# S4 convolution layer, low-rank experts, adapted gated MLP, shared and routed experts

A Trainium2 kernel in Tile, and a series of changes to it. Each change is traced through the code, then its result is given.

Layer 0 builds 32 convolution kernels by heads of 8, stores them padded in the DRAM tile `kpad`, reloads them as Toeplitz blocks and multiplies on TensorE, then applies gated low-rank experts. The next part runs a gated MLP with per-batch adapters in eight groups, and then, over four blocks of 512 tokens, shared experts in four slices `sw[j]`; slices 1 to 3 use a seven-product scheme in `seven`. Routing work is threaded into `shared` by hooks, and routed tokens are gathered from `zd` by indirect DMA, put through expert weights picked at run time, and stored in `yd`. PSUM banks come from three pools with 2, 2 and 4 slots, and SBUF tiles rotate by tag. Tile orders conflicting accesses to a tile by the order in which the code traces them and gives a slot back only after all accesses to its tenant.

## The inputs

The reference program's inputs, by name, type and shape:

~~~text
x: float32 [64, 32, 512]
itok_B_8_3872: int32 [64]
itok_B_2_6: int32 [64]
L0_cond_log_dt: float32 [32]
L0_cond_C: float32 [32, 64, 2]
L0_cond_log_A_real: float32 [32, 64]
L0_cond_A_imag: float32 [32, 64]
L0_cond_D: float32 [32]
L0_ffn_weight: float32 [512, 512]
L0_ffn_lora_A: float32 [8, 512, 16]
L0_ffn_lora_B: float32 [8, 16, 512]
L0_ffn_gw1: float32 [32, 512]
L0_ffn_gb1: float32 [32]
L0_ffn_ln_gamma: float32 [32]
L0_ffn_ln_beta: float32 [32]
L0_ffn_gw2: float32 [8, 32]
L0_ffn_gb2: float32 [8]
L1_cond_W_gate: float32 [1376, 512]
L1_cond_W_up: float32 [1376, 512]
L1_cond_W_down: float32 [512, 1376]
L1_cond_A_gate: float32 [1, 16, 16, 512]
L1_cond_B_gate: float32 [1, 16, 1376, 16]
L1_cond_A_up: float32 [1, 16, 16, 512]
L1_cond_B_up: float32 [1, 16, 1376, 16]
L1_cond_A_down: float32 [1, 16, 16, 1376]
L1_cond_B_down: float32 [1, 16, 512, 16]
L1_ffn_gate_w: float32 [16, 512]
L1_ffn_w_gate_up: float32 [16, 256, 512]
L1_ffn_w_down: float32 [16, 512, 128]
L1_ffn_shared_w_gate_up: float32 [1024, 512]
L1_ffn_shared_w_down: float32 [512, 512]
~~~

## The kernel

This version passes the check below. Parts that the changes do not touch are left out, as marked.

~~~python
from contextlib import ExitStack
import numpy as np
import concourse.bass as bass
import concourse.tile as tile
from concourse import mybir
from concourse._compat import with_exitstack
F32 = mybir.dt.float32
I32 = mybir.dt.int32
AF = mybir.ActivationFunctionType
ALU = mybir.AluOpType
AX = mybir.AxisListType
PSUM = bass.MemoryType.PSUM
DRAM = bass.MemoryType.DRAM
P = 128
B, H, L = 64, 32, 512
NS = 64
TB, NTB = 512, 4
HB = TB // B
NC = L // P
NT = B * H // P
E0, R0, G0 = 8, 16, 32
CAP = int(3.0 * B * H / E0)
F, NF = 1376, 11
E1 = 16
QC = P // 4
NS1 = 4
NTE = 47
NTU = 42
NA, NB = 16, 32
NQ = NA + NB
KW = 640
SLOT = 1536
GB = 8
NG, TG = B // GB, GB * H
HG = GB // 2
RK = 16
TW = HG * RK // 2
DW = L // 2 + 2 * TW
FP = NF * P
BW = L // 2
NJ = (NF + 1) // 2
NQ_A = NC + NJ
AW = 2 * RK * NQ_A
TWO_PI_HI = 6.28125
TWO_PI_LO = 2.0 * np.pi - 6.28125
LN2_HI = 0.693145751953125
LN2_LO = np.log(2.0) - 0.693145751953125
MAGIC = 12582912.0
EDGE = 3.1415925
C_ID, C_ONE, C_POS, C_L, C_R = 0, 128, 256, 304, 308
C_SGN, C_B1, C_B2, C_IOTA = 310, 311, 315, 319
C_OWN = 335
C_HALF = 339
NCONST = 355
D_UP, D_COL, D_TOK = 0, 128, 256
NDISP = 272
# ... lines 57 to 85 left out
def kernel_body(ctx: ExitStack, tc: tile.TileContext, a: dict, out: bass.AP):
# ... lines 87 to 89 left out
    const = ctx.enter_context(tc.tile_pool(name="const", bufs=1))
    keep = ctx.enter_context(tc.tile_pool(name="keep", bufs=1, side="right"))
    dram = ctx.enter_context(tc.tile_pool(name="dram", bufs=1, space=DRAM))
    ps_mm = ctx.enter_context(tc.tile_pool(name="ps_mm", bufs=2, space=PSUM))
    ps_td = ctx.enter_context(tc.tile_pool(name="ps_td", bufs=2, space=PSUM))
    ps_acc = ctx.enter_context(tc.tile_pool(name="ps_acc", bufs=4, space=PSUM))
    def bank(pool, name):
        return pool.tile([P, TB], F32, tag="bank", name=name)
    def over(x, n):
        return x.unsqueeze(2).to_broadcast([x.shape[0], x.shape[1], n])
    def rows(x, n):
        return x.unsqueeze(1).to_broadcast([x.shape[0], n, x.shape[1]])
    first = ExitStack()
    wl0 = first.enter_context(tc.tile_pool(name="wl0", bufs=1))
    cst = const.tile([P, NCONST], F32, name="cst")
    s4 = wl0.tile([P, 5, H], F32, name="s4")
    nc.sync.dma_start(s4, a["s4"])
    nc.sync.dma_start(cst, a["cst"])
    dsk = wl0.tile([1, H], F32, name="dsk")
    nc.gpsimd.dma_start(dsk, a["dskip"])
    ints = wl0.tile([P, 2, B], I32, name="ints")
    nc.gpsimd.dma_start(ints[:, 0, :], a["length"].partition_broadcast(P))
    nc.gpsimd.dma_start(ints[:, 1, :], a["lora_idx"].partition_broadcast(P))
    row0 = wl0.tile([P, 3 * G0 + E0], F32, name="row0")
    nc.gpsimd.dma_start(row0, a["row0"].partition_broadcast(P))
    gw2 = wl0.tile([G0, E0], F32, name="gw2")
    nc.gpsimd.dma_start(gw2, a["gw2"])
    ag = wl0.tile([P, NC, G0 + P], F32, name="ag")
    nc.gpsimd.dma_start(ag, a["ag"])
    gw = const.tile([P, NC, QC], F32, name="gw")
    nc.gpsimd.dma_start(gw, a["gw"])
    ident = cst[:, C_ID : C_ID + P]
    ones = cst[:, C_ONE : C_ONE + P]
    def col(i):
        return cst[:, i : i + 1]
    def top2(v, oh, best, low, pool):
        t, n = v.shape[1], v.shape[2]
        iota = rows(cst[:, C_IOTA : C_IOTA + n], t)
        at = pool.tile([P, t], F32, tag="top_at", name="top_at")
        cand = pool.tile([P, t, n], F32, tag="top_cand", name="top_cand")
        rest = pool.tile([P, t, n], F32, tag="top_rest", name="top_rest")
# ... lines 131 to 140 left out
    xall = keep.tile([P, NC, H, B], F32, name="xall")
# ... lines 142 to 144 left out
    w0 = wl0.tile([P, NC + 1, L], F32, name="w0")
    nc.sync.dma_start(w0, a["w0"])
    kpad = dram.tile([H, KW], F32, name="kpad")
    intf = wl0.tile([P, 2, B], F32, name="intf")
    mlen = wl0.tile([P, NC, B], F32, name="mlen")
# ... lines 150 to 153 left out
    wcond = cond.enter_context(tc.tile_pool(name="wcond", bufs=1, side="right"))
    lora = cond.enter_context(tc.tile_pool(name="lora", bufs=2, side="right"))
    stream = cond.enter_context(tc.tile_pool(name="stream", bufs=4, side="right"))
    sums_d = dram.tile([NF, P, 4 * BW], F32, name="sums_d")
    shared_d = dram.tile([P, 3 * BW], F32, name="shared_d")
    blocks = {}
    def fetch(n):
        g, j = divmod(n, NF)
        blocks[n] = stream.tile([P, 7 * BW], F32, tag="w", name=f"w_{n}")
        if g == 0:
            nc.sync.dma_start(blocks[n][:, 0 : 4 * BW], a["cw"][j])
        else:
            nc.sync.dma_start(blocks[n][:, 0 : 3 * BW], a["cw"][j][:, 0 : 3 * BW])
            nc.sync.dma_start(blocks[n][:, 3 * BW :], sums_d[j])
    def block(n, i):
        return blocks[n][:, i * BW : (i + 1) * BW]
    def combine(n):
        a11, a12, a22, a21, s2, s3, s4 = (block(n, i) for i in range(7))
        tt(s3, a11, a21, ALU.subtract)
        tt(a21, a21, a22, ALU.add)
        tt(s2, a21, a11, ALU.subtract)
        tt(s4, a12, s2, ALU.subtract)
        (nc.gpsimd if n < 2 else nc.sync).dma_start(sums_d[n], blocks[n][:, 3 * BW :])
    wn = wcond.tile([P, NF, 2, DW], F32, name="wn")
    room = [
        [lora.tile([P, 2 * FP], F32, tag="wb", name="kgen"), 2 * FP],
        [lora.tile([P, 2, NC, P], F32, tag="wr", name="kgen_more", bufs=1).rearrange("p k c t -> p (k c t)"), NC * 2 * P],
    ]
    def small(n=H):
        part = next(r for r in room if r[1] >= n)
        part[1] -= n
        return part[0][:, part[1] : part[1] + n]
    def by_head(n, k):
        return small(n * k).rearrange("p (n k) -> p n k", k=k)
    zero = small(P - 1)[:H]
    nc.gpsimd.memset(zero, 0.0)
    nc.gpsimd.dma_start(kpad[:, 0 : P - 1], zero)
    def run(*streams):
        while streams:
            streams = [x for x in streams if next(x, run) is not run]
    def exp_parts(x, n):
# ... lines 195 to 205 left out
        return m, s.bitcast(F32)
    def sine(o, theta, k, at):
        if at is None:
            yield ts(k, theta, 1.0 / (2 * np.pi), MAGIC, ALU.mult, ALU.add)
            yield ts(k, k, MAGIC, None, ALU.subtract)
        else:
            yield ts(k, theta, 1.0 / (2 * np.pi), col(at + 1), ALU.mult, ALU.add)
            yield ts(k, k, MAGIC, MAGIC, ALU.add, ALU.subtract)
        yield stt(o, k, -TWO_PI_HI, theta, ALU.mult, ALU.add)
        yield stt(o, k, -TWO_PI_LO, o, ALU.mult, ALU.add)
        if at is None:
            yield ts(o, o, -EDGE, EDGE, ALU.max, ALU.min)
            nc.scalar.activation(o, o, AF.Sin)
        else:
            yield ts(o, o, col(at + 2), col(at + 3), ALU.max, ALU.min)
            nc.scalar.activation(o, o, AF.Sin, bias=col(at))
    a_im, c_both = s4[:, 2, :], s4[:, 3:5, :]
    start = small(1)
# ... lines 224 to 226 left out
    def exponential(o, x):
        m, s = yield from exp_parts(x, H)
        yield stt(o, m, 1.0, s, ALU.add, ALU.mult)
    run(exponential(dt, s4[:, 0, :]), exponential(a_re, s4[:, 1, :]))
    im, nre = small(), small()
    tt(im, a_im, dt, ALU.mult)
    stt(nre, a_re, -1.0, dt, ALU.mult, ALU.mult)
    pos = cst[:, C_POS : C_POS + NQ]
    dec, th, kk, sn1 = (by_head(HB, NQ) for _ in range(4))
    kk2, sn2 = by_head(HB, NA), by_head(HB, NA)
    th3, k3, sn3 = (by_head(2, H) for _ in range(3))
    ksb = by_head(HB, NB)
    p_re, q_im = small(), small()
    class Kernels:
        def __init__(self, q):
            self.q, self.hs = q, slice(q * HB, (q + 1) * HB)
        def decays(self):
            tt(dec, over(nre[:, self.hs], NQ), rows(pos, HB), ALU.mult)
            nc.scalar.activation(dec, dec, AF.Exp)
        def angles(self):
            yield tt(th, over(im[:, self.hs], NQ), rows(pos, HB), ALU.mult)
            yield from sine(sn1, th, kk, C_B1)
        def more_angles(self):
            yield from sine(sn2, th[:, :, 0:NA], kk2, C_B2)
        def weighed(self):
            hs, self.wk = self.hs, kk2
            yield tt(sn1[:, :, NA:NQ], sn1[:, :, NA:NQ], dec[:, :, NA:NQ], ALU.mult)
            yield tt(self.wk, sn1[:, :, 0:NA], over(p_re[:, hs], NA), ALU.mult)
            yield tt(sn2, sn2, over(q_im[:, hs], NA), ALU.mult)
            yield tt(self.wk, self.wk, sn2, ALU.add)
            yield tt(self.wk, self.wk, dec[:, :, 0:NA], ALU.mult)
        def products(self):
            self.kp = bank(ps_td, f"kp_{self.q}")
            for i in range(HB):
                mm(self.kp[:NA, i * NB : (i + 1) * NB], self.wk[:, i, :], sn1[:, i, NA:NQ], start=True, stop=True)
        def to_memory(self):
            hs = self.hs
            nc.vector.tensor_copy(ksb[:NA], self.kp[:NA, 0 : HB * NB].rearrange("a (h b) -> a h b", b=NB))
            tt(ksb[0:1, :, 0], ksb[0:1, :, 0], dsk[:, hs], ALU.add)
            to = kpad[hs, P - 1 : P - 1 + L].rearrange("h (a b) -> a h b", b=NB)
            nc.scalar.dma_start(to, ksb[:NA])
        def steps(self):
            yield self.decays()
            yield from self.angles()
            yield from self.more_angles()
            yield from self.weighed()
    early = Kernels(0)
    rden, t0, t1 = small(), small(), small()
    def angles():
        yield early.decays()
        yield nc.vector.tensor_copy(th3[:, 0, :], im)
        yield ts(th3[:, 1, :], im, 0.5, None, ALU.mult)
        yield from sine(sn3, th3, k3, None)
        yield from early.angles()
        yield from early.more_angles()
        yield tt(t0, a_re, a_re, ALU.mult)
        yield tt(t1, a_im, a_im, ALU.mult)
        yield tt(t0, t0, t1, ALU.add)
        yield nc.vector.reciprocal(rden, t0)
        yield ts(rden, rden, 2.0, None, ALU.mult)
    def product(out, x, re, im, sign=1):
        yield tt(by_re, x, rows(re, 2), ALU.mult)
        yield tt(by_im, x, rows(im, 2), ALU.mult)
        parts = by_re[:, 0, :], by_im[:, 1, :]
        yield tt(out[0], *parts[::sign], ALU.subtract)
        yield tt(out[1], by_re[:, 1, :], by_im[:, 0, :], ALU.add)
    v, by_re, by_im = (by_head(2, H) for _ in range(3))
    def coefficients():
        m, s = yield from exp_parts(nre, H)
        e1, cm1, n_re, n_im, w0, w1 = (small() for _ in range(6))
        yield tt(e1, m, s, ALU.mult)
# ... lines 298 to 301 left out
        yield tt(n_re, n_re, cm1, ALU.add)
        yield from product((v[:, 0, :], v[:, 1, :]), c_both, n_re, n_im)
        yield from product((w0, w1), v, a_re, a_im, -1)
        yield stt(p_re, w0, col(C_SGN), rden, ALU.mult, ALU.mult)
        yield tt(q_im, w1, rden, ALU.mult)
    run(angles(), coefficients())
    run(early.weighed())
    early.products()
    nc.vector.tensor_copy(intf, ints)
    early.to_memory()
    for _ in range(5):
        mm(bank(ps_mm, "unread"), ident, xT[0][:, 0, :], start=True, stop=True)
    for j in range(NC):
        ts(mlen[:, j, :], intf[:, 0, :], col(C_L + j), None, ALU.is_gt)
    row_a, row_b = const.tile([P, B], I32, name="row_a"), const.tile([P, 3, NG], I32, name="row_b")
    own = wl0.tile([P, 3, NG], I32, name="own")
    rows_f = wl0.tile([P, B + 3 * NG], F32, name="rows_f")
    nc.gpsimd.dma_start(own, a["lora_own"])
    def table_rows():
        ts(rows_f[:, 0:B], intf[:, 1, :], float(P), col(C_L), ALU.mult, ALU.add)
        nc.vector.tensor_copy(row_a, rows_f[:, 0:B])
        nc.vector.tensor_copy(rows_f[:, B:], own.rearrange("p k g -> p (k g)"))
        up, down = rows_f[:, B : B + 2 * NG], rows_f[:, B + 2 * NG :]
        ts(up, up, float(RK), col(C_R), ALU.mult, ALU.add)
        ts(down, down, float(RK), col(C_R + 1), ALU.mult, ALU.add)
        nc.vector.tensor_copy(row_b.rearrange("p k g -> p (k g)"), rows_f[:, B:])
    class Adapters:
        def __init__(self, g):
            self.g, self.step = g, 0
            self.wa = lora.tile([P, GB, AW], F32, tag="wa", name=f"wa_{g}", bufs=1)
            self.wb = lora.tile([P, 2 * FP], F32, tag="wb", name=f"wb_{g}")
            self.wd = lora.tile([P, L], F32, tag="wd", name=f"wd_{g}")
        def rows(self, n):
            g = self.g
            for i in range(self.step, min(self.step + n, GB + 3)):
                if i < GB:
                    at = bass.IndirectOffsetOnAxis(ap=row_a[:, g * GB + i : g * GB + i + 1], axis=0)
                    to, src = self.wa[:, i, :], a["la"]
                else:
                    k = i - GB
                    at = bass.IndirectOffsetOnAxis(ap=row_b[:, k, g : g + 1], axis=0)
                    to, src = self.wd, a["ld"]
                    if k < 2:
                        to, src = self.wb[:, k * FP : (k + 1) * FP], a["lb"]
                nc.vector.memset(to[:, 0:1], 0.0)
                nc.gpsimd.indirect_dma_start(to, None, src, at)
            self.step += n
        def all(self):
            return self.wa.rearrange("p b (i q) -> p b i q", q=NQ_A), self.wb, self.wd
    def columns(g, j):
        lo = j // NJ * RK
        src = got[g][0][:, :, lo : lo + RK, NC + j % NJ].rearrange("p (h s b) r -> p s h b r", h=2, s=2)
        for half in range(2):
            at = half * (TW + L // 2)
            to = wn[:, j, :, at : at + TW].rearrange("p s (b r) -> p s b r", r=RK)
            nc.vector.tensor_copy(to, src[:, :, half])
    def gathered_down(g):
        wr = lora.tile([P, 2, NC, P], F32, tag="wr", name=f"wr_{g}", bufs=1)
# ... lines 360 to 365 left out
    x1d = dram.tile([NTB, P, NC, TB], F32, name="x1d")
    yd = dram.tile([NTE * P, L], F32, name="yd")
    with tc.tile_pool(name="l0", bufs=1) as l0, tc.tile_pool(name="l0b", bufs=2) as l0b:
        hg = l0.tile([P, NT, G0], F32, name="hg")
        none = l0.tile([P, P], F32, name="none")
        tmp = [l0.tile([P, 4, P], F32, name=f"tmp_{tb}") for tb in range(NTB)]
        mu, var, rstd, nw = (l0.tile([P, NT], F32, name=x) for x in ("mu", "var", "rstd", "nw"))
        gates = l0.tile([P, NT, E0], F32, name="gates_sb")
        oh, best = l0.tile([P, 2, NT, E0], F32, name="oh0"), l0.tile([P, 2, NT], F32, name="best0")
        sg = l0.tile([P, 2, NT], F32, name="sg0")
        cn = bank(ps_acc, "counts")
        def convolved(tb, hl, yT):
            h = tb * HB + hl
            if h % 2 == 0:
                g = l0b.tile([P, 2, L], F32, tag="g", name=f"g_{h}", bufs=3)
                for i, n in ((0, 1), (1, 1)) if h == 0 else ((0, 2),):
                    src = kpad.offset + (h + i) * KW
                    src = bass.AP(tensor=kpad.tensor, offset=src, ap=[[1, P], [KW, n], [1, L]])
                    load = nc.sync.dma_start(g[:, i : i + n, :], src)
                if hl == HB - 2 and tb > 0:
                    with tc.issue_after(load.ins):
                        for n in ((0, 1), (2, 3), ())[tb - 1]:
                            fetch(n)
                        for j in range((tb - 1) * 4, min(tb * 4, NF)):
                            nc.sync.dma_start(wn[:, j, :, TW : TW + L // 2], a["cn"][j])
                if h == HB - 2:
                    with tc.issue_after(load.ins):
                        for later in range(1, NTB):
                            nc.sync.dma_start(xT[later], a["xT"][later])
                toeplitz.append(g)
            g = toeplitz[-1]
            y = bank(ps_mm, f"y_{h}")
            cols = slice(hl * B, (hl + 1) * B)
            for d in range(NC):
                mm(
                    y[:, d * B : NC * B],
                    g[:, h % 2, d * P : (d + 1) * P],
                    xT[tb][:, 0 : NC - d, cols],
                    start=(d == 0),
                    stop=(d == NC - 1),
                )
            tt(yT[:, :, cols], y[:, 0 : NC * B].rearrange("p (c b) -> p c b", b=B), mlen, ALU.mult)
            if tb in (1, 2):
                coming[0].rows(1)
        def by_tokens(tb, yT):
            for i in range(4):
                n = tb * 4 + i
                gt = bank(ps_td, f"gt_{n}")
                for c in range(NC):
                    mm(
                        gt[:, 0 : G0 + P],
                        yT[:, c, i * P : (i + 1) * P],
                        ag[:, c, :],
                        start=(c == 0),
                        stop=(c == NC - 1),
                    )
                tt(hg[:, n, :], gt[:, 0:G0], row0[:, 0:G0], ALU.add)
                nc.scalar.copy(tmp[tb][:, i, :], gt[:, G0 : G0 + P])
        def normed(tb):
            ns = slice(tb * 4, tb * 4 + 4)
            h, m, v, r, w = hg[:, ns, :], mu[:, ns], var[:, ns], rstd[:, ns], nw[:, ns]
            sq = l0b.tile([P, 4, G0], F32, tag="sq", name=f"sq_{tb}", bufs=1)
# ... lines 428 to 443 left out
        def turned(tb):
            tr = bank(ps_td, f"hgT_{tb}")
            for i in range(4):
                nc.tensor.transpose(tr[:G0, i * P : (i + 1) * P], hg[:, tb * 4 + i, :], ident)
            hT = l0b.tile([P, TB], F32, tag="tw", name=f"hT_{tb}")
            nc.scalar.copy(hT[:G0], tr[:G0, :])
            return hT
        def gated(tb, hT):
            gp = bank(ps_td, f"gates_{tb}")
            for i in range(4):
                mm(gp[:, i * E0 : (i + 1) * E0], hT[:G0, i * P : (i + 1) * P], gw2, start=True, stop=True)
            return gp
        def chosen(tb, gp):
            ns = slice(tb * 4, tb * 4 + 4)
            to = gates[:, ns, :]
            tt(to, gp[:, 0 : 4 * E0].rearrange("p (n e) -> p n e", e=E0), rows(row0[:, 3 * G0 :], 4), ALU.add)
            run(top2(to, oh[:, :, ns, :], best[:, :, ns], -1e30, l0))
        def counted(tb):
            for n in range(tb * 4, tb * 4 + 4):
                mm(cn[:, 0 : 2 * E0], ones, oh[:, :, n, :], start=(n == 0), stop=(n == NT - 1))
        def main(yT, ps, o, cs=range(NC)):
            for c in cs:
                mm(
                    ps,
                    w0[:, c, o * P : (o + 1) * P],
# ... lines 469 to 472 left out
        def added(tb, o, ps):
            tt(xT[tb][:, o, :], xT[tb][:, o, :], ps, ALU.add)
        toeplitz, coming = [], []
        for tb in range(NTB):
            if tb == 1:
                coming.append(Adapters(0))
                got = [coming[0].all()]
            yT = l0b.tile([P, NC, TB], F32, tag="yT", name=f"yT_{tb}")
            later = Kernels(tb + 1) if tb + 1 < NTB else None
            steps = later.steps() if later is not None else iter(())
            for hl in range(HB):
                convolved(tb, hl, yT)
                next(steps, None)
                next(steps, None)
                if hl == 1 and tb > 0:
                    counted(tb - 1)
                if tb == NTB - 1:
                    for j in range(hl, NF, HB):
                        columns(0, j)
            by_tokens(tb, yT)
            run(steps)
            if tb == 2:
                wr = gathered_down(0)
            ps = [bank(ps_acc, f"main_{tb}_{o}") for o in range(2)]
            main(yT, ps[0], 0)
            if later is not None:
                later.products()
            normed(tb)
            if later is not None:
                later.to_memory()
            if tb >= 2:
                combine(tb - 2)
# ... lines 505 to 514 left out
            if tb == NTB - 1:
                nc.scalar.activation(l0.tile([P, 1], F32, name="one_exp"), col(C_SGN), AF.Exp)
# ... lines 517 to 537 left out
        allowed = l0.tile([P, 2, E0], F32, name="allowed")
# ... lines 539 to 548 left out
        wgt = l0.tile([P, NT * E0], F32, name="wgt")
        tt(wgt, oh[:, 0, :, :].rearrange("p n e -> p (n e)"), oh[:, 1, :, :].rearrange("p n e -> p (n e)"), ALU.add)
        def weighed(tb):
            flat = tmp[tb].rearrange("p i (e r) -> p (i e) r", r=R0)
            tt(flat, flat, over(wgt[:, tb * 4 * E0 : (tb + 1) * 4 * E0], R0), ALU.mult)
        def across(tb):
            tr = bank(ps_td, f"tmpT_{tb}")
            for i in range(4):
                nc.tensor.transpose(tr[:, i * P : (i + 1) * P], tmp[tb][:, i, :], ident)
            tw = l0b.tile([P, TB], F32, tag="tw", name=f"tw_{tb}")
            nc.scalar.copy(tw, tr)
            return tw
        def raised(tb, tw):
            for o in range(NC):
                up = bank(ps_acc, f"lora_{tb}_{o}")
                mm(up, w0[:, NC, o * P : (o + 1) * P], tw, start=True, stop=True)
                added(tb, o, up)
            nc.gpsimd.dma_start(x1d[tb], xT[tb])
# ... lines 567 to 578 left out
    zd = dram.tile([NT * P, L], F32, name="zd")
    wshared = ctx.enter_context(tc.tile_pool(name="wshared", bufs=1))
    sw = [wshared.tile([P, SLOT], F32, name=f"sw_{j}") for j in range(NS1)]
    for j in range(NS1):
        nc.sync.dma_start(sw[j], a["sw"][j])
    glu = ctx.enter_context(tc.tile_pool(name="glu", bufs=2))
    rt = ctx.enter_context(tc.tile_pool(name="rt", bufs=1))
    disp = rt.tile([P, NDISP], F32, name="disp")
    nc.gpsimd.dma_start(disp, a["disp"])
    lg = rt.tile([P, NT, E1], F32, name="lg")
    oh = rt.tile([P, 2, NT, E1], F32, name="oh")
    best, shr = rt.tile([P, 2, NT], F32, name="best"), rt.tile([P, 2, NT], F32, name="shr")
    mx, sm = rt.tile([P, NT], F32, name="mx"), rt.tile([P, NT], F32, name="sm")
    both = rt.tile([P, NT, E1], F32, name="both")
    posi = rt.tile([P, 2, NT], I32, name="posi")
    tok = rt.tile([P, NTE + 1], I32, name="tok")
    of_tile = rt.tile([1, NTE + 1], I32, name="of_tile")
    zT = xT
    NE = NT * E1
    def logits(q):
        lp = bank(ps_td, f"lp_{q}")
        for c in range(NC):
            for n in range(NTB):
                mine = xall[:, c, n * HB : (n + 1) * HB, q * 16 : (q + 1) * 16]
                mm(lp[n * QC : (n + 1) * QC, 0:P], gw[:, c, :], mine, start=(c == 0), stop=(c == NC - 1))
        lt = glu.tile([P, TB], F32, tag="si", name=f"lt_{q}")[:, 0:P]
        nc.scalar.copy(lt, lp[:, 0:P])
        return lt
    def by_tokens(q, lt):
        lp = bank(ps_td, f"lpt_{q}")
        nc.tensor.transpose(lp[:, 0:P], lt, ident)
        to = lg[:, q * NTB : (q + 1) * NTB, :]
        nc.vector.tensor_copy(to, lp[:, 0:P].rearrange("p (n e) -> p n e", e=QC)[:, :, 0:E1])
    def chosen(q):
# ... lines 613 to 627 left out
        tt(both[:, ns, :], o[:, 0, :, :], o[:, 1, :, :], ALU.add)
    def gate_up(ps, tb, j, which, cs=range(NC), bs=slice(0, B)):
        to = ps.rearrange("p (h b) -> p h b", b=B)[:, :, bs]
        for c in cs:
            i = which * L + c * P
            mine = xall[:, c, tb * HB : (tb + 1) * HB, bs]
            mm(to, sw[j][:, i : i + P], mine, start=(c == 0), stop=(c == NC - 1))
    halves, differences = [], []
    def differ(g):
        b11, b12, b21, b22 = (xall[:, k : k + 2, :, lo : lo + HG] for k in (0, 2) for lo in (g * GB, g * GB + HG))
        halves.append((b11, b12, b21, b22))
        t = l1.tile([P, 4, 2, P], F32, tag="t", name=f"t_{g}")
# ... lines 640 to 645 left out
    def combine_shared(j):
        if j == NS1 - 1:
            ssw.append(l1.tile([P, 4 * BW], F32, tag="t", name="ssw_made"))
# ... lines 649 to 656 left out
    def by_blocks(to, n, i, x):
        for c in range(2):
            mm(to, block(n, i)[:, c * P : (c + 1) * P], x[:, c], start=(c == 0), stop=(c == 1))
    def adapted(g, j, r, wb):
        to = l1.tile([P, 4, 4, P], F32, tag="lo", name=f"los_{g}_{j}", bufs=1)
# ... lines 662 to 675 left out
    kept = ctx.enter_context(tc.tile_pool(name="kept", bufs=1))
    ssw = [kept.tile([P, 3 * BW], F32, name=f"ssw_{j}") for j in range(1, NS1 - 1)]
    l1s = ExitStack()
    l1 = l1s.enter_context(tc.tile_pool(name="l1c", bufs=2))
    def batches(g, c, half=None):
        lo, n = (g * GB, GB) if half is None else (g * GB + half * HG, HG)
        return xall[:, c, :, lo : lo + n]
    def ranks(g, wr):
# ... lines 684 to 693 left out
        r = l1.tile([P, 2, P], F32, tag="r", name=f"rs_{g}")
# ... lines 695 to 698 left out
    def features(half):
        return slice(TW, DW - TW) if half == 0 else slice(0, L // 2)
    class Group:
        def __init__(self, g):
            self.g = g
            self.zp = [[bank(ps_acc, f"zp_{g}_{half}_{s}") for s in range(2)] for half in range(2)]
        def down(self, j, at):
            for half in range(2):
                lo = half * TW
# ... lines 708 to 715 left out
        def own(self):
# ... lines 717 to 726 left out
            self.zt = [l1.tile([P, L], F32, tag="zt", name=f"zt_{self.g}_{half}", bufs=3) for half in range(2)]
# ... lines 728 to 731 left out
        def turn_own(self):
            ps = bank(ps_td, f"rdt_{self.g}")
            nc.tensor.transpose(ps[:, 0:P], rdm, ident)
            self.rd = l1.tile([P, P], F32, tag="rd", name=f"rd_{self.g}")
            nc.scalar.copy(self.rd, ps[:, 0:P])
# ... lines 737 to 756 left out
    rdm = l1.tile([P, GB * RK], F32, name="rdm", bufs=1)
    past = None
    for g in range(NG):
# ... lines 760 to 762 left out
        for j in range(NF):
# ... lines 764 to 776 left out
            gu = l1.tile([P, 4, P], F32, tag="gu", name=f"gus_{g}_{j}")
# ... lines 778 to 793 left out
            si = glu.tile([P, TB], F32, tag="si", name=f"si_{g}_{j}")[:, 0:TG]
            nc.scalar.activation(si, flat[:, 0:TG], AF.Silu)
            at = glu.tile([P, TB], F32, tag="at", name=f"at_{g}_{j}")[:, 0:TG]
# ... lines 797 to 840 left out
    TH = TB // 2
    def quarters(tb):
        return [xT[tb][:, k : k + 2, lo : lo + TH] for k in (0, 2) for lo in (0, TH)]
    def differing(tb, t):
        b11, b12, b21, b22 = quarters(tb)
        yield tt(t[0], b12, b11, ALU.subtract)
        yield tt(t[1], b22, t[0], ALU.subtract)
        yield tt(t[2], b22, b12, ALU.subtract)
        yield tt(t[3], b21, t[1], ALU.subtract)
    def in_place_of(tb):
        return [xT[tb][:, i, :].rearrange("p (c t) -> p c t", c=2) for i in range(4)]
    def seven(tb, j, banks, si, at, done):
        b11, b12, b21, b22 = quarters(tb)
        t1, t2, t3, t4 = diffs[tb]
        gate, up = (x.rearrange("p (k t) -> p k t", k=2) for x in (si, at))
        def products(k, *parts):
            ps = bank(banks[k % len(banks)], f"sgu_{tb}_{j}_{k}").rearrange("p (k t) -> p k t", k=2)
            for i, (w, x) in enumerate(parts):
                w = sw[j][:, w * BW :] if w < 4 else ssw[j - 1][:, (w - 4) * BW :]
                for c in range(2):
                    mm(ps[:, i, :], w[:, c * P : (c + 1) * P], x[:, c, :], start=(c == 0), stop=(c == 1))
            return ps
        ps = products(0, (0, b11), (4, t2))
        nc.scalar.copy(gate, ps)
        tt(gate[:, 1], gate[:, 1], gate[:, 0], ALU.add)
        ps = products(1, (3, t4), (5, t3))
        tt(up, ps, rows(gate[:, 1], 2), ALU.add)
        tt(up[:, 0], up[:, 0], ps[:, 1], ALU.add)
        done("gate", j)
        ps = products(2, (1, b21), (6, b22))
        tt(gate, gate, ps, ALU.add)
        ps = products(3, (2, t1))
        tt(gate[:, 1], gate[:, 1], ps[:, 0], ALU.add)
        tt(up[:, 1], up[:, 1], ps[:, 0], ALU.add)
    diffs = {}
    def shared(tb, behind=None, midway=None, hooks=None, first=None):
        op = []
        hooks = hooks or {}
        def done(*step):
            if step in hooks:
                hooks[step]()
        def down(j, at):
            if j == 0:
                op.extend(bank(ps_acc, f"op_{tb}_{o}") for o in range(NC))
            for o in range(NC):
                i = 2 * L + o * P
                mm(op[o], sw[j][:, i : i + P], at, start=(j == 0), stop=(j == NS1 - 1))
            done("down", j)
        before = None
        for j in range(NS1):
            if j > 0:
                si = glu.tile([P, TB], F32, tag="si", name=f"ssi_{tb}_{j}")
                at = glu.tile([P, TB], F32, tag="at", name=f"sat_{tb}_{j}")
                seven(tb, j, (ps_mm,) if hooks else (ps_mm, ps_mm, ps_td, ps_td), si, at, done)
                pair = [si, at]
            elif first is not None:
                pair = first()
            else:
                banks = ps_mm if hooks else (ps_mm, ps_td)[j % 2]
                pair = []
                for which in range(2):
                    pair.append(bank(banks, f"sgu_{tb}_{j}_{which}"))
                    gate_up(pair[-1], tb, j, which)
                    if which == 0:
                        done("gate", j)
            done("products", j)
            if j == 0:
                si = glu.tile([P, TB], F32, tag="si", name=f"ssi_{tb}_{j}")
                at = glu.tile([P, TB], F32, tag="at", name=f"sat_{tb}_{j}")
            nc.scalar.activation(si, pair[0], AF.Silu)
            product = tt(at, si, pair[1], ALU.mult)
            if j == 0 and tb == 1:
                diffs[tb] = in_place_of(0)
                run(differing(tb, diffs[tb]))
            if j == 0:
                x1 = pools[tb // 2].tile([P, NC, TB], F32, tag="acc", name=f"x1_{tb}")
                nc.sync.dma_start(x1, x1d[tb])
                acc.append(x1)
            done("up", j)
            if behind is not None:
                with tc.issue_after(product.ins):
                    behind(j)
            if before is not None:
                down(j - 1, before)
            before = at
            if j == 1 and midway is not None:
                midway()
        down(NS1 - 1, before)
        for o in range(NC):
            tt(x1[:, o, :], x1[:, o, :], op[o], ALU.add)
    def begun():
        pair = [bank(ps_mm, f"sgu_0_0_{which}") for which in range(2)]
        there, last = slice(0, B - 16), slice(B - 16, B)
        gate_up(pair[0], 0, 0, 0, bs=there)
        past.down(NF - 1, before)
        past.own()
        gate_up(pair[1], 0, 0, 1, range(0, 2), there)
# ... lines 938 to 941 left out
        wbig = wide.enter_context(tc.tile_pool(name="wbig", bufs=1, side="right"))
        wall.append(wbig.tile([P, E1, SLOT], F32, name="wall"))
# ... lines 944 to 948 left out
        pools.append(ctx.enter_context(tc.tile_pool(name="early", bufs=2)))
        sums = routing.enter_context(tc.tile_pool(name="ssw", bufs=1))
        ssw[-1] = sums.tile([P, 3 * BW], F32, name="ssw_last")
        nc.gpsimd.dma_start(ssw[-1], shared_d)
        lt = logits(NG // 2 - 1)
        gate_up(pair[0], 0, 0, 0, bs=last)
        gate_up(pair[1], 0, 0, 1, bs=last)
        by_tokens(NG // 2 - 1, lt)
        t = pools[0].tile([P, NC, TB], F32, tag="acc", name="t_0").rearrange("p i (c t) -> p i c t", c=2)
        diffs[0] = [t[:, i] for i in range(4)]
        run(differing(0, diffs[0]))
        return pair
    def summed(x, n, step):
        pad, s, k = n // 2 * step, 1, 0
        while s < n:
            d = s * step
            tt(x[:, 1 - k, pad:], x[:, k, pad:], x[:, k, pad - d : pad + n * step - d], ALU.add)
            s, k = 2 * s, 1 - k
        return x[:, k, pad:]
    class Places:
        def __init__(self):
            rw = routing.enter_context(tc.tile_pool(name="rtw", bufs=1))
            self.rb = routing.enter_context(tc.tile_pool(name="rtb", bufs=2))
            self.cum = rw.tile([P, 2, NE // 2 + NE], F32, name="cum")
            self.tot, self.place = rw.tile([P, NE], F32, name="tot"), rw.tile([P, NT, E1], F32, name="place")
            self.cut = rw.tile([P, 2, E1 // 2 + E1], F32, name="cut")
            self.ntl, self.base = rw.tile([P, E1], F32, name="ntl"), rw.tile([P, E1], F32, name="base")
            self.pos, self.til, self.off = (rw.tile([P, 2, NT], F32, name=x) for x in ("pos", "til", "off"))
            self.owner = rw.tile([1, NTE + 1], F32, name="owner")
            nc.vector.memset(self.cum[:, :, 0 : NE // 2], 0.0)
            nc.vector.memset(self.cut[:, :, 0 : E1 // 2], 0.0)
            self.made = []
        def counts(self):
            flat = both.rearrange("p n e -> p (n e)")
            ahead, total = bank(ps_td, "ahead"), bank(ps_td, "total")
            mm(total[:, 0:NE], ones, flat, start=True, stop=True)
            mm(ahead[:, 0:NE], disp[:, D_UP : D_UP + P], flat, start=True, stop=True)
            cum, cut, ntl, base, place = self.cum, self.cut, self.ntl, self.base, self.place
            nc.vector.tensor_copy(self.tot, total[:, 0:NE])
# ... lines 988 to 1019 left out
        def one_hot(self, i):
            k, ns = i % 2, slice(i // 2 * 4, i // 2 * 4 + 4)
            at_row = self.rb.tile([P, 4, P], F32, tag="at_row", name=f"at_row_{i}")
            at = disp[:, D_COL : D_COL + P]
            tt(at_row, rows(at, 4), over(self.off[:, k, ns], P), ALU.is_equal)
            in_tile = self.rb.tile([P, 4, NTE + 1], F32, tag="in_tile", name=f"in_tile_{i}")
# ... lines 1026 to 1029 left out
        def listed(self, i):
# ... lines 1031 to 1041 left out
            if i == NQ_L - 1:
                nc.vector.tensor_copy(tok, self.held[:, 0 : NTE + 1])
    NQ_L = 2 * NT // 4
    last_choice = chosen(NG // 2 - 1)
    def half_chosen():
        next(last_choice)
        next(last_choice)
    def begin_places():
        run(last_choice)
        places.append(Places())
        counted.append(places[0].counts())
    counted = []
    def listing(i):
        def both_engines():
            if i < NQ_L:
                places[0].one_hot(i)
            if i > 0:
                places[0].listed(i - 1)
        return both_engines
    def wflat():
        return wall[0].rearrange("p e s -> p (e s)")
    def gathered(t):
        zr = pool_of[0].tile([P, L], F32, tag="zr", name=f"zr_{t}", bufs=3)
        nc.gpsimd.indirect_dma_start(
            zr, None, zd[:, :], bass.IndirectOffsetOnAxis(ap=tok[:, t : t + 1], axis=0)
        )
        return zr
    def turned(t, zr):
        ps = bank(ps_td, f"zrp_{t}")
        for c in range(NC):
            nc.tensor.transpose(ps[:, c * P : (c + 1) * P], zr[:, c * P : (c + 1) * P], ident)
        x = pool_of[0].tile([P, NC, P], F32, tag="zx" if mm_of[0] is ps_mm else "zr", name=f"zx_{t}", bufs=2 if mm_of[0] is ps_mm else 3)
        nc.scalar.copy(x.rearrange("p c t -> p (c t)"), ps)
        return x
    def weights_of(t):
        return nc.tensor.snap(nc.tensor.value_load(of_tile[0:1, t : t + 1], min_val=0, max_val=E1 - 1) * SLOT)
    def gated(t, x, start):
        ps = bank(mm_of[0], f"egu_{t}")
        for c in range(NC):
            mm(ps[:, 0:256], x[:, c, :], wflat()[:, bass.ds(start + c * 256, 256)], start=(c == 0), stop=(c == NC - 1))
        si = pool_of[0].tile([P, P], F32, tag="esi", name=f"esi_{t}")
        nc.scalar.activation(si, ps[:, 0:P], AF.Silu)
        at = pool_of[0].tile([P, P], F32, tag="eat", name=f"eat_{t}")
# ... lines 1085 to 1087 left out
    def flipped(t, at):
        ps = bank(acc_of[0], f"eap_{t}")
        nc.tensor.transpose(ps[:, 0:P], at, ident)
        x = pool_of[0].tile([P, P], F32, tag="eax", name=f"eax_{t}")
        flips.append(nc.vector.tensor_copy(x, ps[:, 0:P]))
        return x
    def lowered(t, start, x):
        ps = bank(acc_of[0], f"ey_{t}")
        mm(ps, x, wflat()[:, bass.ds(start + 1024, L)], start=True, stop=True)
        y = pool_of[0].tile([P, L], F32, tag="ey", name=f"eys_{t}")
        nc.vector.tensor_copy(y, ps)
        nc.sync.dma_start(yd[t * P : (t + 1) * P, :], y)
    def worked(lo, hi, x=None, spare=iter(())):
        x = turned(lo, gathered(lo)) if x is None else x
        late, start, later = None, weights_of(lo), None
        for t in range(lo, hi):
            at = gated(t, x, start)
            if t + 1 < hi:
                later = weights_of(t + 1)
                x = turned(t + 1, gathered(t + 1))
            if late is not None:
                lowered(*late)
            late = (t, start, flipped(t, at))
            start = later
            if t >= 4:
                with tc.issue_after(flips[-1].ins):
                    next(spare, None)
        lowered(*late)
    experts, pool_of, ahead, acc_of, mm_of = ExitStack(), [], [], [ps_acc], [ps_mm]
    def more():
        routing.close()
        pool_of.append(experts.enter_context(tc.tile_pool(name="ex", bufs=2)))
        ahead.append(turned(0, gathered(0)))
        used = nc.values_load(of_tile[0:1, NTE : NTE + 1], min_val=0, max_val=NTE)
        acc_of[0] = mm_of[0] = ps_td
        with tc.If(used > NTU):
            worked(NTU, NTE)
        acc_of[0], mm_of[0] = ps_acc, ps_mm
    hooks = {
        ("up", 0): half_chosen,
        ("gate", 1): begin_places,
        ("down", 0): lambda: next(counted[0]),
        ("gate", 2): lambda: next(counted[0]),
        ("up", 2): lambda: (next(counted[0]), places[0].positions()),
        ("gate", 3): lambda: places[0].owners(),
        ("up", 3): listing(0),
    }
    shared(0, hooks=hooks, first=begun)
    steps = [("gate", 0), ("up", 0), ("gate", 1), ("up", 1), ("down", 0), ("gate", 2), ("up", 2), ("down", 1)]
    shared(1, hooks={("products", NS1 - 1): more} | {s: listing(i + 1) for i, s in enumerate(steps)})
    ordered.close()
    def last_differences():
        for tb in range(2, NTB):
            diffs[tb] = in_place_of(3 - tb)
            yield from differing(tb, diffs[tb])
    worked(0, NTU, ahead[0], spare=last_differences())
    experts.close()
    wide.close()
    pools.append(ctx.enter_context(tc.tile_pool(name="late_acc", bufs=2, side="right")))
    late = ctx.enter_context(tc.tile_pool(name="late", bufs=1, side="right"))
    ssw[-1] = late.tile([P, 3 * BW], F32, name="ssw_late")
    nc.sync.dma_start(ssw[-1], shared_d)
    with tc.tile_pool(name="fin", bufs=NT) as fin:
        order = [q * NTB + tb for tb in range(NTB) for q in range(NTB)]
        pairs = []
        def rows_of(lo, hi, held=True):
            for n in order[lo:hi]:
                g = [fin.tile([P, L], F32, tag=f"g{k}", name=f"g{k}_{n}", bufs=(NT, 6)[k]) for k in range(2)]
                for k in range(2):
                    if held:
                        nc.vector.memset(g[k][:, 0:1], 0.0)
                    at = bass.IndirectOffsetOnAxis(ap=posi[:, k, n : n + 1], axis=0)
                    nc.gpsimd.indirect_dma_start(g[k], None, yd[:, :], at)
                pairs.append(g)
        def weighed(lo, hi):
            for i in range(lo, hi):
                n, g = order[i], pairs[i]
                ts(g[0], g[0], shr[:, 0, n : n + 1], None, ALU.mult)
                stt(g[0], g[1], shr[:, 1, n : n + 1], g[0], ALU.mult, ALU.add)
        cuts = (0, 0, 3, 6, 9, 13, NT)
        def sums(j):
            weighed(cuts[j], cuts[j + 1])
            rows_of(3 * (j + 1), min(3 * (j + 2), NT))
# ... lines 1171 to 1186 left out
def _layout(v):
    n = {k: np.asarray(x) for k, x in v.items()}
    def chunks(w, reverse=False):
        w = w.reshape(NC, P, -1)
        return (w[:, ::-1] if reverse else w).transpose(1, 0, 2)
    def reversed_cols(w):
        return w.reshape(w.shape[0], -1, P)[:, :, ::-1].reshape(w.shape)
# ... lines 1194 to 1203 left out
    own = np.stack([np.tile(own[:, 0], 2), np.tile(own[:, 1], 2), own.reshape(NG, GB)])
# ... lines 1205 to 1212 left out
    def padded(w):
        return np.concatenate([w, np.zeros((NF * P - F, w.shape[1]), w.dtype)]).reshape(NF, P, -1)
# ... lines 1215 to 1220 left out
    def by_row(w, nk):
        return w.reshape(E1, RK, nk, P).transpose(0, 3, 1, 2)
# ... lines 1223 to 1231 left out
    def whole(gu, dn):
        return gu.reshape(2, P, NC, P), reversed_cols(dn.T)
# ... lines 1234 to 1247 left out
def kernel(**inputs):
# ... lines 1249 to 1252 left out
    for name, x in _layout(inputs).items():
        arrays[f"in_{name}"] = x
        aps[name] = nc.dram_tensor(f"in_{name}", x.shape, mybir.dt.from_np(x.dtype), kind="ExternalInput").ap()
    out = nc.dram_tensor("out", (NTB, P, NC, TB), F32, kind="ExternalOutput").ap()
# ... lines 1257 to 1262 left out
~~~

## The check

Each version is built for the chip and then run in the instruction-level simulator with its race detector on. The run must end, and the outputs must be finite and agree with the reference within bounds. A version can fail by a data race (a PSUM bank conflict among them), a semaphore race, a deadlock, NaN or inf, wrong values, a read of memory that it has not written, or a refusal by the build. The simulator fills memory that was never written with NaN and refuses most reads of bytes that still belong to an earlier tile. Tile gives a tile its slot at its first write; tiles of one tag take their slots in the order in which the code first writes them, while other ready work may be reordered; a deadlock over slots is found when the kernel is built.

## Change 1, to the kernel above

~~~diff
--- before.py
+++ after.py
@@ -235,20 +235,24 @@
     dec, th, kk, sn1 = (by_head(HB, NQ) for _ in range(4))
     kk2, sn2 = by_head(HB, NA), by_head(HB, NA)
     th3, k3, sn3 = (by_head(2, H) for _ in range(3))
-    ksb = by_head(HB, NB)
+    held = by_head(HB, NB)
     p_re, q_im = small(), small()
     class Kernels:
-        def __init__(self, q):
-            self.q, self.hs = q, slice(q * HB, (q + 1) * HB)
+        def __init__(self, h, n=HB):
+            self.n, self.hs = n, slice(h, h + n)
+            self.room = [x[:, h % HB : h % HB + n] for x in (dec, th, kk, sn1, kk2, sn2)]
         def decays(self):
-            tt(dec, over(nre[:, self.hs], NQ), rows(pos, HB), ALU.mult)
+            dec = self.room[0]
+            tt(dec, over(nre[:, self.hs], NQ), rows(pos, self.n), ALU.mult)
             nc.scalar.activation(dec, dec, AF.Exp)
         def angles(self):
-            yield tt(th, over(im[:, self.hs], NQ), rows(pos, HB), ALU.mult)
+            th, kk, sn1 = self.room[1:4]
+            yield tt(th, over(im[:, self.hs], NQ), rows(pos, self.n), ALU.mult)
             yield from sine(sn1, th, kk, C_B1)
         def more_angles(self):
-            yield from sine(sn2, th[:, :, 0:NA], kk2, C_B2)
+            yield from sine(self.room[5], self.room[1][:, :, 0:NA], self.room[4], C_B2)
         def weighed(self):
+            dec, _, _, sn1, kk2, sn2 = self.room
             hs, self.wk = self.hs, kk2
             yield tt(sn1[:, :, NA:NQ], sn1[:, :, NA:NQ], dec[:, :, NA:NQ], ALU.mult)
             yield tt(self.wk, sn1[:, :, 0:NA], over(p_re[:, hs], NA), ALU.mult)
@@ -256,12 +260,13 @@
             yield tt(self.wk, self.wk, sn2, ALU.add)
             yield tt(self.wk, self.wk, dec[:, :, 0:NA], ALU.mult)
         def products(self):
-            self.kp = bank(ps_td, f"kp_{self.q}")
-            for i in range(HB):
-                mm(self.kp[:NA, i * NB : (i + 1) * NB], self.wk[:, i, :], sn1[:, i, NA:NQ], start=True, stop=True)
+            self.kp = bank(ps_td, f"kp_{self.hs.start}")
+            for i in range(self.n):
+                mm(self.kp[:NA, i * NB : (i + 1) * NB], self.wk[:, i, :], self.room[3][:, i, NA:NQ], start=True, stop=True)
         def to_memory(self):
-            hs = self.hs
-            nc.vector.tensor_copy(ksb[:NA], self.kp[:NA, 0 : HB * NB].rearrange("a (h b) -> a h b", b=NB))
+            hs, n = self.hs, self.n
+            ksb = held[:, hs.start % HB : hs.start % HB + n]
+            nc.vector.tensor_copy(ksb[:NA], self.kp[:NA, 0 : n * NB].rearrange("a (h b) -> a h b", b=NB))
             tt(ksb[0:1, :, 0], ksb[0:1, :, 0], dsk[:, hs], ALU.add)
             to = kpad[hs, P - 1 : P - 1 + L].rearrange("h (a b) -> a h b", b=NB)
             nc.scalar.dma_start(to, ksb[:NA])
@@ -270,10 +275,10 @@
             yield from self.angles()
             yield from self.more_angles()
             yield from self.weighed()
-    early = Kernels(0)
+    early, second = Kernels(0, HB - 2), Kernels(HB - 2, 2)
     rden, t0, t1 = small(), small(), small()
     def angles():
-        yield early.decays()
+        yield Kernels(0).decays()
         yield nc.vector.tensor_copy(th3[:, 0, :], im)
         yield ts(th3[:, 1, :], im, 0.5, None, ALU.mult)
         yield from sine(sn3, th3, k3, None)
@@ -309,10 +314,14 @@
     early.products()
     nc.vector.tensor_copy(intf, ints)
     early.to_memory()
+    run(second.angles(), second.more_angles())
+    for j in range(NC):
+        ts(mlen[:, j, :], intf[:, 0, :], col(C_L + j), None, ALU.is_gt)
+    run(second.weighed())
     for _ in range(5):
         mm(bank(ps_mm, "unread"), ident, xT[0][:, 0, :], start=True, stop=True)
-    for j in range(NC):
-        ts(mlen[:, j, :], intf[:, 0, :], col(C_L + j), None, ALU.is_gt)
+    second.products()
+    second.to_memory()
     row_a, row_b = const.tile([P, B], I32, name="row_a"), const.tile([P, 3, NG], I32, name="row_b")
     own = wl0.tile([P, 3, NG], I32, name="own")
     rows_f = wl0.tile([P, B + 3 * NG], F32, name="rows_f")
@@ -478,7 +487,7 @@
                 coming.append(Adapters(0))
                 got = [coming[0].all()]
             yT = l0b.tile([P, NC, TB], F32, tag="yT", name=f"yT_{tb}")
-            later = Kernels(tb + 1) if tb + 1 < NTB else None
+            later = Kernels((tb + 1) * HB) if tb + 1 < NTB else None
             steps = later.steps() if later is not None else iter(())
             for hl in range(HB):
                 convolved(tb, hl, yT)
@@ -860,15 +869,16 @@
                 for c in range(2):
                     mm(ps[:, i, :], w[:, c * P : (c + 1) * P], x[:, c, :], start=(c == 0), stop=(c == 1))
             return ps
-        ps = products(0, (0, b11), (4, t2))
+        ps = products(0, (0, b11), (6, b22))
         nc.scalar.copy(gate, ps)
-        tt(gate[:, 1], gate[:, 1], gate[:, 0], ALU.add)
-        ps = products(1, (3, t4), (5, t3))
-        tt(up, ps, rows(gate[:, 1], 2), ALU.add)
-        tt(up[:, 0], up[:, 0], ps[:, 1], ALU.add)
+        ps = products(1, (1, b21), (4, t2))
+        tt(up[:, 0], gate[:, 0], ps[:, 1], ALU.add)
+        tt(gate[:, 0], gate[:, 0], ps[:, 0], ALU.add)
+        tt(gate[:, 1], gate[:, 1], up[:, 0], ALU.add)
         done("gate", j)
-        ps = products(2, (1, b21), (6, b22))
-        tt(gate, gate, ps, ALU.add)
+        ps = products(2, (3, t4), (5, t3))
+        tt(up[:, 1], up[:, 0], ps[:, 1], ALU.add)
+        tt(up[:, 0], up[:, 1], ps[:, 0], ALU.add)
         ps = products(3, (2, t1))
         tt(gate[:, 1], gate[:, 1], ps[:, 0], ALU.add)
         tt(up[:, 1], up[:, 1], ps[:, 0], ALU.add)
@@ -953,10 +963,10 @@
         lt = logits(NG // 2 - 1)
         gate_up(pair[0], 0, 0, 0, bs=last)
         gate_up(pair[1], 0, 0, 1, bs=last)
-        by_tokens(NG // 2 - 1, lt)
         t = pools[0].tile([P, NC, TB], F32, tag="acc", name="t_0").rearrange("p i (c t) -> p i c t", c=2)
         diffs[0] = [t[:, i] for i in range(4)]
         run(differing(0, diffs[0]))
+        by_tokens(NG // 2 - 1, lt)
         return pair
     def summed(x, n, step):
         pad, s, k = n // 2 * step, 1, 0
@@ -1060,8 +1070,8 @@
         return both_engines
     def wflat():
         return wall[0].rearrange("p e s -> p (e s)")
-    def gathered(t):
-        zr = pool_of[0].tile([P, L], F32, tag="zr", name=f"zr_{t}", bufs=3)
+    def gathered(t, tag="zr", bufs=3):
+        zr = pool_of[0].tile([P, L], F32, tag=tag, name=f"zr_{t}", bufs=bufs)
         nc.gpsimd.indirect_dma_start(
             zr, None, zd[:, :], bass.IndirectOffsetOnAxis(ap=tok[:, t : t + 1], axis=0)
         )
~~~

The change splits the first head block's kernel build into `early` and `second`, reorders the products and sums in `seven`, moves `by_tokens` after `differing`, and parameterizes `gathered`. Two things are to be checked: whether `second.angles()` writes its slice of `th` before the interleaved `second.more_angles()` reads it, and whether `gate` and `up` in `seven` still end with the same sums of products.

`run` takes one `next` from each stream per pass, in argument order. The first `next` of `second.angles()` issues `tt(th, over(im[:, self.hs], NQ), rows(pos, self.n), ALU.mult)`; only then does `second.more_angles()` issue its first step, which reads `self.room[1][:, :, 0:NA]`. Both use heads 6:8 of `th`, so Tile orders the read behind the write. `early` holds 0:6, and `Kernels(0).decays()` fills `dec` for all 8 heads, so `second.weighed()` finds its part written. The two `to_memory` calls store heads 0 to 5 and 6 to 7 of `kpad`.

In `seven`, let A be (0, b11), B (4, t2), C (3, t4), D (5, t3), E (1, b21), G (6, b22), X (2, t1). The new lines end with `gate` halves A+E and G+A+B+X, and `up` halves A+B+D+C and A+B+D+X. The removed lines ended with the same four sums.

`by_tokens` still fills `lg` inside `begun`, before hook `("up", 0)` advances `last_choice`; `gathered` is called with its defaults.

Verdict: it passes the check.

Result: the version passed the check.

## Change 2, to the kernel above

~~~diff
--- before.py
+++ after.py
@@ -860,15 +860,16 @@
                 for c in range(2):
                     mm(ps[:, i, :], w[:, c * P : (c + 1) * P], x[:, c, :], start=(c == 0), stop=(c == 1))
             return ps
-        ps = products(0, (0, b11), (4, t2))
+        ps = products(0, (0, b11), (6, b22))
         nc.scalar.copy(gate, ps)
-        tt(gate[:, 1], gate[:, 1], gate[:, 0], ALU.add)
-        ps = products(1, (3, t4), (5, t3))
-        tt(up, ps, rows(gate[:, 1], 2), ALU.add)
-        tt(up[:, 0], up[:, 0], ps[:, 1], ALU.add)
+        ps = products(1, (1, b21), (4, t2))
+        tt(up[:, 0], gate[:, 0], ps[:, 1], ALU.add)
+        tt(gate[:, 0], gate[:, 0], ps[:, 0], ALU.add)
+        tt(gate[:, 1], gate[:, 1], up[:, 0], ALU.add)
         done("gate", j)
-        ps = products(2, (1, b21), (6, b22))
-        tt(gate, gate, ps, ALU.add)
+        ps = products(2, (3, t4), (5, t3))
+        tt(up[:, 1], up[:, 0], ps[:, 1], ALU.add)
+        tt(up[:, 0], up[:, 1], ps[:, 0], ALU.add)
         ps = products(3, (2, t1))
         tt(gate[:, 1], gate[:, 1], ps[:, 0], ALU.add)
         tt(up[:, 1], up[:, 1], ps[:, 0], ALU.add)
~~~

The change regroups the first three product pairs in `seven` and rewrites the additions that build `gate` and `up` from them. Two things are to be checked: whether each half of `gate` and `up` ends as the same sum of the seven products as before, and whether `up[:, 0]`, now holding an intermediate sum, is read by every consumer of that sum before it is overwritten.

Let A be the product (0, b11), B (4, t2), C (3, t4), D (5, t3), E (1, b21), G (6, b22), X (2, t1). The old lines gave `gate` A+E and A+B+G+X, and `up` A+B+C+D and A+B+D+X. The new ones copy A and G into `gate`, set `up[:, 0]` to A+B, then make `gate` A+E and G+A+B. The third pair makes `up[:, 1]` A+B+D and `up[:, 0]` A+B+D+C, and X joins `gate[:, 1]` and `up[:, 1]`. All four sums have the same terms.

A+B stands in `up[:, 0]` for two consumers: `tt(gate[:, 1], gate[:, 1], up[:, 0], ALU.add)` and `tt(up[:, 1], up[:, 0], ps[:, 1], ALU.add)`. Both precede `tt(up[:, 0], up[:, 1], ps[:, 0], ALU.add)`, so Tile orders the overwrite behind both reads. A is likewise read from `gate[:, 0]` one line before E is added there. Each new add has at most one `ps` operand, the most the Trainium skill's page "PSUM — Partial Sum Buffer" allows a VectorE instruction.

Verdict: it passes the check.

Result: the version passed the check.

## Change 3, on top of change 1

~~~diff
--- before.py
+++ after.py
@@ -963,6 +963,7 @@
         lt = logits(NG // 2 - 1)
         gate_up(pair[0], 0, 0, 0, bs=last)
         gate_up(pair[1], 0, 0, 1, bs=last)
+        by_tokens(NG // 2 - 1, lt)
         t = pools[0].tile([P, NC, TB], F32, tag="acc", name="t_0").rearrange("p i (c t) -> p i c t", c=2)
         diffs[0] = [t[:, i] for i in range(4)]
         run(differing(0, diffs[0]))
@@ -1127,7 +1128,7 @@
     def more():
         routing.close()
         pool_of.append(experts.enter_context(tc.tile_pool(name="ex", bufs=2)))
-        ahead.append(turned(0, gathered(0)))
+        ahead.append(gathered(0, "zx", 2))
         used = nc.values_load(of_tile[0:1, NTE : NTE + 1], min_val=0, max_val=NTE)
         acc_of[0] = mm_of[0] = ps_td
         with tc.If(used > NTU):
@@ -1144,7 +1145,9 @@
     }
     shared(0, hooks=hooks, first=begun)
     steps = [("gate", 0), ("up", 0), ("gate", 1), ("up", 1), ("down", 0), ("gate", 2), ("up", 2), ("down", 1)]
-    shared(1, hooks={("products", NS1 - 1): more} | {s: listing(i + 1) for i, s in enumerate(steps)})
+    def first_turned():
+        ahead[0] = turned(0, ahead[0])
+    shared(1, hooks={("products", NS1 - 1): more, ("down", NS1 - 2): first_turned} | {s: listing(i + 1) for i, s in enumerate(steps)})
     ordered.close()
     def last_differences():
         for tb in range(2, NTB):
~~~

The change adds a `by_tokens` call before `differing`, gathers tile 0 into tag `zx`, and moves its `turned` to the `("down", NS1 - 2)` hook. Two things are to be checked: whether the `zx` slots let `zr_0` outlive the `tc.If` block and `zx_0` then get its own, and whether both `by_tokens` calls find `lt` intact and leave the same `lg`.

`more` runs at `("products", NS1 - 1)` of `shared(1)`, after `("down", 1)` has filled `tok`. `gathered(0, "zx", 2)` puts `zr_0` in one of two `zx` slots; its 512 floats per partition equal the size of `zx_0`. Inside `tc.If`, `mm_of[0]` is `ps_td`, so `turned` and `gathered` both ask for tag `"zr"`, and `zr_0` keeps its slot. `mm_of[0]` returns to `ps_mm`; then, still at j = 3, `down(j - 1, before)` fires `("down", 2)`. `first_turned` writes `zx_0` into the second slot. `zx_1`, the third tile of the tag, follows the four transposes that read `zr_0`.

`lt` has tag `si`, two slots, and no `si` tile is written between `logits` and `return pair`. Both transposes therefore read the same `lt`. The second `lpt` bank reuses the `ps_td` slot of `lp`, whose reader `nc.scalar.copy(lt, lp[:, 0:P])` precedes both. `lg[:, 12:16, :]` receives equal values twice, before `half_chosen` advances `last_choice`.

Verdict: it passes the check.

Result: the version passed the check.
